# A change to a kernel

A Trainium2 kernel in Tile for eight cores. Each change is traced through the code before it is run; then its result is given, and at the end why.

## The inputs

From the reference program:

~~~python
kernel_name = 'mk_seq_postln_d1_jaxref_r4_12b041'
~~~

The reference program's inputs, by name, type and shape, before any split over the cores:

~~~text
L0_attn_x: bfloat16 [4, 1024, 512]
L0_attn_Wq: bfloat16 [512, 512]
L0_attn_Wk: bfloat16 [512, 32]
L0_attn_Wv: bfloat16 [512, 32]
L0_attn_Wo: bfloat16 [512, 512]
L0_attn_bo: bfloat16 [512]
L0_ffn_gate_w: bfloat16 [512, 1536]
L0_ffn_up_w: bfloat16 [512, 1536]
L0_ffn_down_w: bfloat16 [1536, 512]
L0_ffn_gate_scale: bfloat16 [1536]
L0_ffn_up_scale: bfloat16 [1536]
L0_ffn_down_scale: bfloat16 [512]
~~~

## The kernel

This version passes the check below. Lines that stand in the diff are not repeated here, as marked.

~~~python
from contextlib import ExitStack
import numpy as np
import ml_dtypes
import concourse.bass as bass
import concourse.tile as tile
from concourse import mybir
BF = mybir.dt.bfloat16
F32 = mybir.dt.float32
U16 = mybir.dt.uint16
ALU = mybir.AluOpType
ACT = mybir.ActivationFunctionType
AX = mybir.AxisListType
BIG = -1.0e9
GROUPS = [list(range(8))]
def input_shard_spec():
    return {
        "L0_attn_x": (("core_a", "core_b"), None, None),
        "L0_ffn_gate_w": ("core_a", ("core_b", "hbm")),
        "L0_ffn_up_w": ("core_a", ("core_b", "hbm")),
        "L0_ffn_down_w": (("core_b", "hbm"), "core_a"),
        "L0_ffn_gate_scale": (("core_b", "hbm"),),
        "L0_ffn_up_scale": (("core_b", "hbm"),),
        "L0_ffn_down_scale": ("core_a",),
    }
def _bf(a):
    return np.ascontiguousarray(np.asarray(a, np.float32).astype(ml_dtypes.bfloat16))
def _tables():
    pos = np.arange(-128, 1024).astype(np.float32)
    inv = np.exp(-np.log(np.float32(10000.0)) * (np.arange(0, 16, 2).astype(np.float32) / 16))
    th = pos[None, :] * inv.astype(np.float32)[:, None]
    cos = np.ones((32, 1152), np.float32)
    sin = np.zeros((32, 1152), np.float32)
    cos[0:8] = np.cos(th)
    cos[8:16] = np.cos(th)
    sin[0:8] = -np.sin(th)
    sin[8:16] = np.sin(th)
    cs = np.stack([np.tile(cos, (4, 1)), np.tile(sin, (4, 1))], axis=1)
    swap = np.zeros((128, 128), np.float32)
    for p in range(128):
        d = p % 32
        q = p + 8 if d < 8 else (p - 8 if d < 16 else p)
        swap[q, p] = 1.0
    ident = np.eye(128, dtype=np.float32)
# ... lines 44 to 85 stand in the diff
    nc = tc.nc
    out = outs[0]
    x = ins["L0_attn_x"]
    cs_np, fi_np, st_np, dy_np = _tables()
    cs_d = nc.inline_tensor(cs_np, name="cs_tab")
    fi_d = nc.inline_tensor(fi_np, name="fi_tab")
    st_d = nc.inline_tensor(st_np, name="st_tab")
    dy_d = nc.inline_tensor(dy_np, name="dy_tab")
    NST = st_np.shape[1]
    NDY = dy_np.shape[1] // 2
    pid = nc.sync.partition_id()
    half = pid % 2
# ... lines 98 to 104 stand in the diff
    ):
        nhalf = cp.tile([128, 1], F32, name="nhalf")
        nc.gpsimd.memset(nhalf[:], -0.5)
        warm = cp.tile([128, 1], F32, name="warm")
# ... lines 109 to 357 stand in the diff
            nc.vector.bn_aggr(mv[:], stt[:])
            ve = wp.tile([128, 1], F32, name="ve")
# ... lines 360 to 374 stand in the diff
            nc.scalar.copy(x1T[:, :, b * 128:(b + 1) * 128], pt[:])
        def ffn_h(ch):
            N = slice(256 * ch, 256 * ch + 256)
            for it in range(12):
                fp = psF.tile([128, 2, 256], F32, name="fp", tag="F")
                for m in range(2):
                    for c in range(4):
                        s = (c // 2) * 4 + it // 3
                        i0 = (it % 3) * 128
                        nc.tensor.matmul(fp[:, m, :], lhsT=wgv[:, s, m, c % 2, i0:i0 + 128], rhs=x1T[:, c, N],
                                         start=(c == 0), stop=(c == 3), skip_group_check=True)
                th = wp.tile([128, 256], F32, name="th")
                nc.scalar.activation(th[:], fp[:, 0, :], ACT.Tanh, scale=0.5)
                uu = wp.tile([128, 256], BF, name="uu")
                nc.scalar.copy(uu[:], fp[:, 1, :])
                gg = wp.tile([128, 256], BF, name="gg")
                nc.vector.scalar_tensor_tensor(gg[:], th[:], 1.0, fp[:, 0, :], op0=ALU.add, op1=ALU.mult)
                nc.vector.tensor_tensor(hT[:, it, N], gg[:], uu[:], op=ALU.mult)
        def ffn_out(b):
            yp = psA.tile([128, 512], F32, name="y2p", tag="A")
            nc.tensor.matmul(yp[:], lhsT=ident, rhs=x1[:, b, :], start=True, stop=False)
            for it in range(12):
                nc.tensor.matmul(yp[:].rearrange("p (a o) -> p a o", a=2), lhsT=hT[:, it, 128 * b:128 * b + 128],
# ... lines 398 to 423 stand in the diff
~~~

## The check

Each version is built for the chip and then run in the instruction-level simulator with its race detector on. The run must end, and the outputs must be finite and agree with the reference within bounds. A version can fail by a data race, a semaphore race, a deadlock, NaN or inf, wrong values, a read of memory that it has not written, or a refusal by the build. The simulator fills memory that was never written with NaN and refuses most reads of bytes that still belong to an earlier tile. Tile gives a tile its slot at its first write; tiles of one tag take their slots in the order in which the code first writes them, while other ready work may be reordered; a deadlock over slots is found when the kernel is built.

## Change 1, to the kernel above

~~~diff
--- before.py
+++ after.py
@@ -44,42 +44,43 @@
     r = np.arange(32)
     low = np.where(r[:, None] <= r[None, :], BIG, 0.0)
     high = np.where(r[:, None] > r[None, :], BIG, 0.0)
-    win = np.zeros((32, 160), np.float32)
-    win[:, 0:32] = low.T
-    win[:, 128:160] = high.T
-    win4 = np.tile(win, (4, 1))
-    win0 = np.zeros((2, 128, 4, 160), np.float32)
+    strips = np.tile(np.concatenate([low.T, high.T], axis=1), (4, 1))
+    win0 = np.zeros((2, 128, 160), np.float32)
     for h in range(2):
         for t in range(4):
-            w = win4.copy()
+            w = np.zeros((32, 160), np.float32)
+            w[:, 0:32] = low.T
+            w[:, 128:160] = high.T
             if h == 0:
                 w[:, : 128 - 32 * t] = BIG
-            win0[h, :, t] = w
-    trilow = np.tile(low, (4, 1))
-    trihigh = np.tile(high, (4, 1))
-    eye32 = np.tile(np.eye(32, dtype=np.float32), (4, 1))
-    selm = np.zeros((128, 4), np.float32)
-    for hp in range(4):
-        for g in range(4):
-            selm[32 * hp + g, g] = 1.0
-    selm0 = np.zeros((2, 128, 4, 5), np.float32)
-    for h in range(2):
-        selm0[h] = selm[:, :, None]
-        if h == 0:
-            for hp in range(4):
-                for t in range(4):
-                    for c in range(5):
-                        if c == 4 or c < 3 - t:
-                            selm0[h, 32 * hp + 4 + t, :, c] = BIG
-    mpad = np.zeros((128, 4, 32), np.float32)
+            win0[h, 32 * t:32 * t + 32] = w
+    mcon = np.zeros((128, 16), np.float32)
     for t in range(4):
-        mpad[32 * t:32 * t + 32, :, 4 + t] = 1.0
+        for j in range(16):
+            k = 16 * (t % 2) + j
+            mcon[32 * t:32 * t + 32, j] = high[k] if t < 2 else low[k]
+            if t == 0 and j == 0:
+                mcon[0:32, 0] = BIG
+    sel = np.zeros((128, 5, 128), np.float32)
+    for t in range(4):
+        sel[32 * t:32 * t + 16, t, :] = 1.0
+        sel[32 * t:32 * t + 16, 4, 32 * t:32 * t + 32] = 1.0
+        for k in range(1, 32):
+            sel[32 * (k // 16) + 16 + k % 16, t, 96 + k] = 1.0
+        for k in range(32):
+            sel[64 + 32 * (k // 16) + 16 + k % 16, 4, 32 * t + k] = 1.0
+    sel0 = np.stack([sel, sel])
+    for t in range(4):
+        for c in range(4):
+            if c < 3 - t:
+                sel0[0, 16, t, 32 * c:32 * c + 32] = 1.0
+    sel0[0, 16, 4, :] = 1.0
     blk = np.zeros((128, 4), np.float32)
     for t in range(4):
         blk[32 * t:32 * t + 32, t] = 1.0
-    first = np.concatenate([ident, swap], axis=1)
-    static = np.concatenate([win4, trilow, trihigh, eye32, selm, mpad.reshape(128, -1), blk], axis=1)
-    dyn = np.concatenate([win0.reshape(2, 128, -1), selm0.reshape(2, 128, -1)], axis=2)
+    first = np.concatenate([ident, swap, blk], axis=1)
+    static = np.concatenate([strips, mcon, sel.reshape(128, -1)], axis=1)
+    dyn = np.concatenate([win0, sel0.reshape(2, 128, -1)], axis=2)
     dyn = np.transpose(dyn, (1, 0, 2)).reshape(128, -1)
     return _bf(cs.reshape(128, -1)), _bf(first), _bf(static), _bf(dyn)
 def kernel(tc, ins, outs):
@@ -98,7 +99,7 @@
     with (
         tc.sbuf_pool(name="const", bufs=1) as cp,
         tc.sbuf_pool(name="work", bufs=2) as wp,
-        tc.psum_pool(name="psS", bufs=2) as psS,
+        tc.psum_pool(name="psS", bufs=4) as psS,
         tc.psum_pool(name="psA", bufs=2) as psA,
         tc.psum_pool(name="psF", bufs=2) as psF,
         ExitStack() as stack,
@@ -109,249 +110,214 @@
         nc.gpsimd.memset(warm[:], 1.0)
         warm2 = cp.tile([128, 1], F32, name="warm2")
         nc.gpsimd.tensor_tensor(warm2[:], warm[:], nhalf[:], op=ALU.pow)
+        warm3 = cp.tile([128, 1], F32, name="warm3")
+        nc.scalar.activation(warm3[:], warm[:], ACT.Exp)
+        xs = cp.tile([128, 5, 512], BF, name="xs")
+        x0 = x[0]
+        fi = cp.tile([128, 260], BF, name="fi")
+        nc.scalar.dma_start(out=fi[:], in_=fi_d[:, :])
         wraw = cp.tile([128, 2304], BF, name="wraw")
         nc.scalar.dma_start(out=wraw[:, 0:768].rearrange("p (c i) -> p c i", c=2),
                             in_=ins["L0_ffn_gate_w"].rearrange("(c p) i -> p c i", p=128))
         nc.scalar.dma_start(out=wraw[:, 768:1536].rearrange("p (c i) -> p c i", c=2),
                             in_=ins["L0_ffn_up_w"].rearrange("(c p) i -> p c i", p=128))
-        xs = cp.tile([128, 5, 512], BF, name="xs")
-        x0 = x[0]
+        scl = cp.tile([128, 1024], BF, name="scl")
+        nc.scalar.dma_start(out=scl[:, 0:384], in_=ins["L0_ffn_gate_scale"][:].partition_broadcast(128))
+        nc.scalar.dma_start(out=scl[:, 384:768], in_=ins["L0_ffn_up_scale"][:].partition_broadcast(128))
         nc.sync.dma_start(out=xs[:, 0, :], in_=x0[bass.ds(half * 384, 128), :])
         for k in range(2):
             nc.sync.dma_start(
                 out=xs[:, 1 + 2 * k:3 + 2 * k, :],
                 in_=x0[bass.ds(half * 512 + 256 * k, 256), :].rearrange("(n p) c -> p n c", p=128))
-        fi = cp.tile([128, 256], BF, name="fi")
-        nc.scalar.dma_start(out=fi[:], in_=fi_d[:, :])
         wk = cp.tile([128, 4, 32], BF, name="wk")
-        nc.scalar.dma_start(out=wk[:], in_=ins["L0_attn_Wk"].rearrange("(c p) o -> p c o", p=128))
+        nc.sync.dma_start(out=wk[:], in_=ins["L0_attn_Wk"].rearrange("(c p) o -> p c o", p=128))
         wq = cp.tile([128, 4, 512], BF, name="wq")
-        nc.scalar.dma_start(out=wq[:], in_=ins["L0_attn_Wq"].rearrange("(c p) o -> p c o", p=128))
+        nc.sync.dma_start(out=wq[:], in_=ins["L0_attn_Wq"].rearrange("(c p) o -> p c o", p=128))
         cs = cp.tile([128, 2, 640], BF, name="cs")
         nc.sync.dma_start(out=cs[:], in_=cs_d[:, :].rearrange("p (a t) -> p a t", a=2)[:, :, bass.ds(half * 512, 640)])
-        scl = cp.tile([128, 1024], BF, name="scl")
-        nc.scalar.dma_start(out=scl[:, 0:384], in_=ins["L0_ffn_gate_scale"][:].partition_broadcast(128))
-        nc.scalar.dma_start(out=scl[:, 384:768], in_=ins["L0_ffn_up_scale"][:].partition_broadcast(128))
-        wv = cp.tile([128, 4, 32], BF, name="wv")
-        nc.scalar.dma_start(out=wv[:], in_=ins["L0_attn_Wv"].rearrange("(c p) o -> p c o", p=128))
-        nc.scalar.dma_start(out=wraw[:, 1536:2304].rearrange("p (c i) -> p c i", c=3),
-                            in_=ins["L0_ffn_down_w"].rearrange("(c p) i -> p c i", p=128))
-        nc.scalar.dma_start(out=scl[:, 768:1024], in_=ins["L0_ffn_down_scale"][:].partition_broadcast(128))
+        dy = cp.tile([128, NDY], BF, name="dy")
+        nc.sync.dma_start(out=dy[:], in_=dy_d[:, bass.ds(half * NDY, NDY)])
         st = cp.tile([128, NST], BF, name="st")
         nc.sync.dma_start(out=st[:], in_=st_d[:, :])
-        dy = cp.tile([128, NDY], BF, name="dy")
-        nc.sync.dma_start(out=dy[:], in_=dy_d[:, bass.ds(half * NDY, NDY)])
+        nc.sync.dma_start(out=wraw[:, 1536:2304].rearrange("p (c i) -> p c i", c=3),
+                          in_=ins["L0_ffn_down_w"].rearrange("(c p) i -> p c i", p=128))
+        nc.sync.dma_start(out=scl[:, 768:1024], in_=ins["L0_ffn_down_scale"][:].partition_broadcast(128))
+        wv = cp.tile([128, 4, 32], BF, name="wv")
+        nc.sync.dma_start(out=wv[:], in_=ins["L0_attn_Wv"].rearrange("(c p) o -> p c o", p=128))
         wo = cp.tile([128, 4, 512], BF, name="wo")
         nc.sync.dma_start(out=wo[:], in_=ins["L0_attn_Wo"].rearrange("(c p) o -> p c o", p=128))
         bo = cp.tile([128, 512], BF, name="bo")
         nc.sync.dma_start(out=bo[:], in_=ins["L0_attn_bo"][:].partition_broadcast(128))
-        ident, swap = fi[:, 0:128], fi[:, 128:256]
-        o = 0
-        def take(n):
-            nonlocal o
-            r = st[:, o:o + n]
-            o += n
-            return r
-        win4, trilow, trihigh, eye32 = take(160), take(32), take(32), take(32)
-        selm_c = take(4)
-        mpad0 = take(128).rearrange("p (h s) -> p h s", h=4)
-        blk = take(4)
-        win0 = dy[:, 0:640].rearrange("p (t k) -> p t k", t=4)
-        selm = cp.tile([128, 4, 32], BF, name="selm")
-        selm0 = cp.tile([128, 4, 5, 32], BF, name="selm0")
-        mpads = []
+        ident, swap, blkb = fi[:, 0:128], fi[:, 128:256], fi[:, 256:260]
+        strips = st[:, 0:64].rearrange("p (a k) -> p a k", a=2)
+        mcon = st[:, 64:80]
+        sel = st[:, 80:720].rearrange("p (s k) -> p s k", s=5)
+        win0 = dy[:, 0:160]
+        sel0 = dy[:, 160:800].rearrange("p (s k) -> p s k", s=5)
+        blk = cp.tile([128, 4], F32, name="blk")
+        nc.vector.tensor_copy(blk[:], blkb)
         every = cp.tile([128, 4, 8, 512], BF, name="every")
+        wgu = cp.tile([128, 8, 1536], BF, name="wgu")
+        wdn = cp.tile([128, 8, 768], BF, name="wdn")
+        cc = stack.enter_context(tc.collective(replica_groups=GROUPS, shared_outs=[wgu[:], wdn[:], every[:]], sems=6))
+        xT = cp.tile([128, 4, 640], BF, name="xT")
+        def xpose(n):
+            pt = psA.tile([128, 4, 128], BF, name="pt", tag="A")
+            for c in range(4):
+                nc.tensor.transpose(pt[:, c, :], xs[:, n, c * 128:(c + 1) * 128], ident)
+            (nc.vector.tensor_copy if n % 2 else nc.scalar.copy)(xT[:, :, n * 128:(n + 1) * 128], pt[:])
+        def rope(dst, src_ps, cosv, sinv, shape):
+            n = int(np.prod(shape))
+            v = (lambda a: a) if len(shape) == 1 else (lambda a: a.rearrange("p (g t) -> p g t", g=shape[0]))
+            raw = wp.tile([128, n], BF, name=f"raw{n}")
+            nc.scalar.copy(raw[:], src_ps)
+            rp = psF.tile([128, 512], F32, name="rp", tag="F")
+            nc.tensor.matmul(rp[:, 0:n], lhsT=swap, rhs=raw[:], start=True, stop=True)
+            t1 = wp.tile([128, n], BF, name=f"t1{n}")
+            nc.vector.tensor_tensor(v(t1[:]), v(raw[:]), cosv, op=ALU.mult)
+            t2 = wp.tile([128, n], BF, name=f"t2{n}")
+            nc.vector.tensor_tensor(v(t2[:]), v(rp[:, 0:n]), sinv, op=ALU.mult)
+            nc.vector.tensor_tensor(dst, v(t1[:]), v(t2[:]), op=ALU.add)
+        wk4 = cp.tile([128, 4, 4, 32], BF, name="wk4")
+        kT = cp.tile([128, 640], BF, name="kT")
+        kTz = cp.tile([128, 4, 640], BF, name="kTz")
+        qT = cp.tile([128, 4, 4, 128], BF, name="qT")
+        va = cp.tile([128, 17, 33], BF, name="va")
+        vb = cp.tile([128, 4, 4, 33], BF, name="vb")
+        def kproj(a, n):
+            kp = psA.tile([128, 512], F32, name="kp", tag="A")
+            for c in range(4):
+                nc.tensor.matmul(kp[:, 0:n], lhsT=wk4[:, c].rearrange("p a b -> p (a b)"),
+                                 rhs=xT[:, c, a:a + n], start=(c == 0), stop=(c == 3))
+            rope(kT[:, a:a + n], kp[:, 0:n], cs[:, 0, a:a + n], cs[:, 1, a:a + n], (n,))
+            for h in range(4):
+                nc.vector.tensor_scalar(kTz[:, h, a:a + n], kT[:, a:a + n], blk[:, h:h + 1], None, op0=ALU.mult)
+        def qproj(b):
+            qp = psA.tile([128, 4, 128], F32, name="qp", tag="A")
+            s = slice(128 + 128 * b, 256 + 128 * b)
+            for g in range(4):
+                for c in range(4):
+                    nc.tensor.matmul(qp[:, g, :], lhsT=wq[:, c, g * 128:(g + 1) * 128], rhs=xT[:, c, s],
+                                     start=(c == 0), stop=(c == 3), skip_group_check=True)
+            bc = lambda a: a.unsqueeze(1).to_broadcast([128, 4, 128])
+            rope(qT[:, b], qp[:].rearrange("p g t -> p (g t)"), bc(cs[:, 0, s]), bc(cs[:, 1, s]), (4, 128))
+        def vproj(w0, w1):
+            vp = psA.tile([128, 9, 32], F32, name="vp", tag="A")
+            for w in range(w0, w1):
+                for c in range(4):
+                    nc.tensor.matmul(vp[:, w - w0, :], lhsT=xT[:, c, 32 * w:32 * w + 128], rhs=wv[:, c, :],
+                                     start=(c == 0), stop=(c == 3), skip_group_check=True)
+            nc.scalar.copy(va[:, w0:w1, 0:32], vp[:, 0:w1 - w0, :])
         wexp = cp.tile([128, 2304], BF, name="wexp")
         wsum = cp.tile([128, 2304], F32, name="wsum")
         wmag = cp.tile([128, 2304], BF, name="wmag")
         wrnd = cp.tile([128, 2304], BF, name="wrnd")
         wmine = cp.tile([128, 2304], BF, name="wmine")
-        scl_up = scl[:, 384:768]
-        wgu = cp.tile([128, 8, 1536], BF, name="wgu")
-        wdn = cp.tile([128, 8, 768], BF, name="wdn")
-        def quantize(a, n):
+        def quantize(a, n, m, c, eng):
             s = slice(a, a + n)
-            if a == 0:
-                nc.vector.tensor_scalar(scl_up, scl_up, 0.5, None, op0=ALU.mult)
+            sc = scl[:, 0:768] if a == 0 else scl[:, 768:1024]
             nc.vector.tensor_scalar(wexp[:, s].bitcast(U16), wraw[:, s].bitcast(U16), 0x7F80, None, op0=ALU.bitwise_and)
             nc.vector.tensor_scalar(wmag[:, s], wexp[:, s], 2.0 ** -6, 1.5 * 2.0 ** 20, op0=ALU.max, op1=ALU.mult)
-            nc.vector.tensor_tensor(wsum[:, s], wraw[:, s], wmag[:, s], op=ALU.add)
-            nc.vector.tensor_tensor(wrnd[:, s], wsum[:, s], wmag[:, s], op=ALU.subtract)
-            if a == 0:
-                nc.vector.tensor_tensor(
-                    wmine[:, s].rearrange("p (m c i) -> p m c i", m=2, c=2),
-                    wrnd[:, s].rearrange("p (m c i) -> p m c i", m=2, c=2),
-                    scl[:, 0:768].rearrange("p (m i) -> p m i", m=2).unsqueeze(2).to_broadcast([128, 2, 2, 384]),
-                    op=ALU.mult)
-            else:
-                nc.vector.tensor_tensor(
-                    wmine[:, s].rearrange("p (c i) -> p c i", c=3),
-                    wrnd[:, s].rearrange("p (c i) -> p c i", c=3),
-                    scl[:, 768:1024].unsqueeze(1).to_broadcast([128, 3, 256]),
-                    op=ALU.mult)
+            eng.tensor_tensor(wsum[:, s], wraw[:, s], wmag[:, s], op=ALU.add)
+            eng.tensor_tensor(wrnd[:, s], wsum[:, s], wmag[:, s], op=ALU.subtract)
+            v = lambda t: t[:, s].rearrange("p (m c i) -> p m c i", m=m, c=c)
+            eng.tensor_tensor(
+                v(wmine), v(wrnd),
+                sc.rearrange("p (m i) -> p m i", m=m).unsqueeze(2).to_broadcast([128, m, c, n // (m * c)]),
+                op=ALU.mult)
         def send_weights(k):
             a, n, dst = ((0, 1536, wgu), (1536, 768, wdn))[k]
             i = cc.remote_dma_broadcast_einops(dst[:], wmine[:, a:a + n], remote_sem=cc.sems[k], repeat="R p f -> S p R f")
             cc.wait_inc(cc.sems[k], i, acquire=[dst[:]])
-        cc = stack.enter_context(tc.collective(replica_groups=GROUPS, shared_outs=[wgu[:], wdn[:], every[:]], sems=6))
-        quantize(0, 1536)
+        nc.vector.tensor_scalar(scl[:, 384:768], scl[:, 384:768], 0.5, None, op0=ALU.mult)
+        quantize(0, 1536, 2, 2, nc.vector)
         send_weights(0)
-        xT = cp.tile([128, 4, 640], BF, name="xT")
-        for n in range(5):
-            pt = psA.tile([128, 4, 128], BF, name="pt", tag="A")
-            for c in range(4):
-                nc.tensor.transpose(pt[:, c, :], xs[:, n, c * 128:(c + 1) * 128], ident)
-            nc.scalar.copy(xT[:, :, n * 128:(n + 1) * 128], pt[:])
-        wk4 = cp.tile([128, 4, 4, 32], BF, name="wk4")
         nc.vector.tensor_copy(wk4[:], wk[:].unsqueeze(2).to_broadcast([128, 4, 4, 32]))
-        def rope(dst, src_ps, cosv, sinv, n, eng):
-            raw = wp.tile([128, n], BF, name=f"raw{n}")
-            nc.scalar.copy(raw[:], src_ps)
-            rp = psF.tile([128, 512], F32, name="rp", tag="F")
-            nc.tensor.matmul(rp[:, 0:n], lhsT=swap, rhs=raw[:], start=True, stop=True)
-            t1 = wp.tile([128, n], BF, name=f"t1{n}")
-            eng.tensor_tensor(t1[:], raw[:], cosv, op=ALU.mult)
-            t2 = wp.tile([128, n], BF, name=f"t2{n}")
-            nc.vector.tensor_tensor(t2[:], rp[:, 0:n], sinv, op=ALU.mult)
-            nc.vector.tensor_tensor(dst, t1[:], t2[:], op=ALU.add)
-        kT = cp.tile([128, 640], BF, name="kT")
-        for (a, n) in ((0, 128), (128, 512)):
-            kp = psA.tile([128, 512], F32, name="kp", tag="A")
-            for c in range(4):
-                nc.tensor.matmul(kp[:, 0:n], lhsT=wk4[:, c].rearrange("p a b -> p (a b)"),
-                                 rhs=xT[:, c, a:a + n], start=(c == 0), stop=(c == 3))
-            rope(kT[:, a:a + n], kp[:, 0:n], cs[:, 0, a:a + n], cs[:, 1, a:a + n], n, nc.vector)
-        qT = cp.tile([128, 4, 512], BF, name="qT")
-        for g in range(4):
-            qp = psA.tile([128, 512], F32, name="qp", tag="A")
-            for c in range(4):
-                nc.tensor.matmul(qp[:], lhsT=wq[:, c, g * 128:(g + 1) * 128], rhs=xT[:, c, 128:640],
-                                 start=(c == 0), stop=(c == 3))
-            rope(qT[:, g, :], qp[:], cs[:, 0, 128:640], cs[:, 1, 128:640], 512, nc.vector)
-        va = cp.tile([128, 17, 33], BF, name="va")
-        nc.gpsimd.memset(va[:, :, 32:33], 1.0)
-        for (w0, w1) in ((0, 9), (9, 17)):
-            vp = psA.tile([128, 9, 32], F32, name="vp", tag="A")
-            for w in range(w0, w1):
-                for c in range(4):
-                    nc.tensor.matmul(vp[:, w - w0, :], lhsT=xT[:, c, 32 * w:32 * w + 128], rhs=wv[:, c, :],
-                                     start=(c == 0), stop=(c == 3))
-            nc.scalar.copy(va[:, w0:w1, 0:32], vp[:, 0:w1 - w0, :])
-        quantize(1536, 768)
+        xpose(0)
+        xpose(1)
+        kproj(0, 256)
+        qproj(0)
+        for n in range(2, 5):
+            xpose(n)
+        quantize(1536, 768, 1, 3, nc.gpsimd)
         send_weights(1)
-        nc.gpsimd.tensor_copy(selm[:], selm_c.unsqueeze(2).to_broadcast([128, 4, 32]))
-        nc.gpsimd.tensor_copy(selm0[:].rearrange("p g c k -> p (g c) k"),
-                              dy[:, 640:660].unsqueeze(2).to_broadcast([128, 20, 32]))
-        vb = cp.tile([128, 4, 4, 33], BF, name="vb")
-        for t in range(4):
-            nc.gpsimd.tensor_scalar(vb[:, :, t, :], va[:, 0:16:4, :], blk[:, t:t + 1], None, op0=ALU.mult)
+        mpads = []
         for i in range(2):
-            mp = cp.tile([128, 4, 32], BF, name=f"mp{i}")
-            nc.gpsimd.tensor_copy(mp[:], mpad0)
+            mp = cp.tile([128, 16, 32], BF, name=f"mp{i}")
+            nc.gpsimd.memset(mp[:, :, 0:16], 0.0)
+            nc.gpsimd.tensor_copy(mp[:, :, 16:32], mcon.unsqueeze(1).to_broadcast([128, 16, 16]))
             mpads.append(mp)
+        xb = cp.tile([128, 4, 512], BF, name="xb")
         wgv = wgu[:].rearrange("p s (m c i) -> p s m c i", m=2, c=2)
         wdv = wdn[:].rearrange("p s (c i) -> p s c i", c=3)
-        OT = cp.tile([128, 4, 512], BF, name="OT")
+        OT = cp.tile([128, 4, 4, 4, 32], BF, name="OT")
         x1T = cp.tile([128, 4, 512], BF, name="x1T")
         x1 = cp.tile([128, 4, 512], BF, name="x1")
         hT = cp.tile([128, 12, 512], BF, name="hT")
-        mTs = {}
-        def mm(out, lhsT, rhs, h, c, start=False, stop=False):
-            P = slice(32 * h, 32 * h + 32)
-            nc.tensor.matmul(out, lhsT=lhsT(P), rhs=rhs(P), start=start, stop=stop,
-                             tile_position=(32 * h, 32 * c), skip_group_check=True)
+        Ds = {}
         def attn_max(b):
             mp = mpads[b % 2]
-            for gp in range(2):
-                for hp in range(2):
-                    S = psS.tile([128, 2, 512], F32, name="S", tag="S")
-                    Sv = S[:, :, 0:320].rearrange("p h (g k) -> p h g k", g=2)
-                    for g in range(2):
+            mpf = mp[:].rearrange("p h s -> p (h s)")
+            for i0 in range(0, 16, 3):
+                nh = min(3, 16 - i0)
+                S = psS.tile([128, 512], F32, name="S", tag="S")
+                Sv = S[:, 0:160 * nh].rearrange("p (h k) -> p h k", h=nh)
+                if b == 0:
+                    nc.tensor.matmul(Sv, lhsT=ident, rhs=win0.unsqueeze(1).to_broadcast([128, nh, 160]),
+                                     start=True, stop=False, skip_group_check=True)
+                else:
+                    nc.tensor.matmul(
+                        S[:, 0:160 * nh].rearrange("p (h a k) -> p h a k", h=nh, k=32)[:, :, 0:5:4, :], lhsT=ident,
+                        rhs=strips.unsqueeze(1).to_broadcast([128, nh, 2, 32]),
+                        start=True, stop=False, skip_group_check=True)
+                for i in range(i0, i0 + nh):
+                    g, h = i // 4, i % 4
+                    for t in range(4):
+                        w0 = 128 * b + 32 * t
+                        nc.tensor.matmul(Sv[32 * t:32 * t + 32, i - i0, :], lhsT=qT[:, b, g, 32 * t:32 * t + 32],
+                                         rhs=kTz[:, h, w0:w0 + 160], start=False, stop=(i == i0 + nh - 1),
+                                         tile_position=(0, 32 * t), skip_group_check=True)
+                nc.vector.tensor_reduce(mpf[:, 33 * i0:33 * (i0 + nh - 1) + 1:33], Sv, axis=AX.X, op=ALU.max, negate=True)
+            D = wp.tile([128, 16, 32], BF, name="D")
+            nc.vector.transpose(D[:].rearrange("p h q -> p (h q)"), mpf)
+            Ds[b] = D
+        def attn_out(b):
+            Df = Ds[b][:].rearrange("p h q -> p (h q)")
+            pm = wp.tile([128, 5, 512], BF, name="pm")
+            sl = sel0 if b == 0 else sel
+            for u in (4, 0, 1, 2, 3):
+                T = psS.tile([128, 512], F32, name="T", tag="S")
+                Tv = T[:].rearrange("p (g h q) -> p g h q", g=4, h=4)
+                nc.tensor.matmul(T[:], lhsT=sl[:, u, :], rhs=Df, start=True, stop=False, skip_group_check=True)
+                for h in range(4):
+                    if u < 4:
+                        w0 = 128 * b + 32 * u
+                        nc.tensor.matmul(Tv[:, :, h, :], lhsT=kTz[:, h, w0 + 32:w0 + 160],
+                                         rhs=qT[:, b, :, 32 * u:32 * u + 32], start=False, stop=(h == 3),
+                                         skip_group_check=True)
+                    else:
                         for t in range(4):
                             w0 = 128 * b + 32 * t
-                            for h2 in range(2):
-                                mm(Sv[32 * t:32 * t + 32, h2, g, :],
-                                   lambda P: qT[P, 2 * gp + g, w0:w0 + 32], lambda P: kT[P, w0:w0 + 160],
-                                   2 * hp + h2, t, start=(g == 0))
-                    for g in range(2):
-                        for t in range(4):
-                            for h2 in range(2):
-                                o_ = Sv[32 * t:32 * t + 32, h2, g, :]
-                                if b == 0:
-                                    mm(o_, lambda P: eye32[P, :], lambda P: win0[P, t, :], 2 * hp + h2, t, stop=True)
-                                else:
-                                    mm(o_.rearrange("p (a k) -> p a k", k=32)[:, 0:5:4, :], lambda P: eye32[P, :],
-                                       lambda P: win4[P, :].rearrange("p (a k) -> p a k", k=32)[:, 0:5:4, :],
-                                       2 * hp + h2, t, stop=True)
-                    nc.vector.tensor_reduce(mp[:, 2 * hp:2 * hp + 2, 2 * gp:2 * gp + 2], Sv, axis=AX.X, op=ALU.max,
-                                            negate=True)
-            mtp = psA.tile([128, 128], BF, name="mtp", tag="A")
-            nc.tensor.transpose(mtp[:], mp[:].rearrange("p h s -> p (h s)"), ident)
-            mT = wp.tile([128, 128], BF, name="mT")
-            nc.scalar.copy(mT[:], mtp[:])
-            mTs[b] = mT
-        def attn_out(b):
-            mT = mTs[b]
-            pm = wp.tile([128, 5, 4, 4, 32], BF, name="pm")
+                            nc.tensor.matmul(Tv[32 * t:32 * t + 32, :, h, :], lhsT=kTz[:, h, w0:w0 + 32],
+                                             rhs=qT[:, b, :, 32 * t:32 * t + 32], start=False, stop=(h == 3),
+                                             tile_position=(0, 32 * t), skip_group_check=True)
+                nc.scalar.activation(pm[:, u, :], T[:], ACT.Exp, scale=32.0 ** -0.5)
             for tp in range(2):
-                nt = 3 - tp
-                for hp in range(2):
-                    T = psS.tile([128, 2, 512], F32, name="T", tag="S")
-                    Tv = T[:, :, 0:128 * nt].rearrange("p h (t g q) -> p h t g q", t=nt, g=4)
-                    H = range(2 * hp, 2 * hp + 2)
-                    for t2 in range(2):
-                        w0 = 128 * b + 64 * tp + 32 * t2
-                        for c in range(4):
-                            for h in H:
-                                mm(Tv[32 * c:32 * c + 32, h - 2 * hp, t2, :, :],
-                                   lambda P: kT[P, w0 + 32 + 32 * c:w0 + 64 + 32 * c], lambda P: qT[P, :, w0:w0 + 32],
-                                   h, c, start=(t2 == 0))
-                    if tp == 0:
-                        for t in range(4):
-                            w0 = 128 * b + 32 * t
-                            for h in H:
-                                mm(Tv[32 * t:32 * t + 32, h - 2 * hp, 2, :, :],
-                                   lambda P: kT[P, w0:w0 + 32], lambda P: qT[P, :, w0:w0 + 32], h, t)
-                        for t in range(4):
-                            for h in H:
-                                mm(Tv[32 * t:32 * t + 32, h - 2 * hp, 2, :, :], lambda P: eye32[P, :],
-                                   lambda P: trilow[P, :].unsqueeze(1).to_broadcast([32, 4, 32]), h, t)
-                    for h in H:
-                        mm(T[96:128, h - 2 * hp, 0:256].rearrange("p (a q) -> p a q", q=32), lambda P: eye32[P, :],
-                           lambda P: trihigh[P, :].unsqueeze(1).to_broadcast([32, 8, 32]), h, 3)
-                    for g in range(4):
-                        for c in range(4):
-                            for h in H:
-                                mm(Tv[32 * c:32 * c + 32, h - 2 * hp, 0:2, g, :],
-                                   lambda P: selm0[P, g, c, :] if b == 0 else selm[P, g, :],
-                                   lambda P: mT[P, 64 * tp:64 * tp + 64].rearrange("p (t q) -> p t q", t=2), h, c,
-                                   stop=(g == 3))
-                        if tp == 0:
-                            for t in range(4):
-                                for h in H:
-                                    mm(Tv[32 * t:32 * t + 32, h - 2 * hp, 2, g, :],
-                                       lambda P: selm0[P, g, 4, :] if b == 0 else selm[P, g, :],
-                                       lambda P: mT[P, 32 * t:32 * t + 32], h, t, stop=(g == 3))
-                    nc.scalar.activation(
-                        pm[:, 3 * tp:3 * tp + nt, :, 2 * hp:2 * hp + 2, :].rearrange("p t g h q -> p h (t g) q"),
-                        T[:, :, 0:128 * nt].rearrange("p h (a q) -> p h a q", q=32), ACT.Exp, scale=32.0 ** -0.5)
                 ov = psA.tile([128, 8, 33], F32, name="ov", tag="A")
                 for t2 in range(2):
                     t = 2 * tp + t2
                     for g in range(4):
-                        nc.tensor.matmul(ov[:, 4 * t2 + g, :], lhsT=pm[:, 3 * tp + t2, g].rearrange("p h q -> p (h q)"),
+                        nc.tensor.matmul(ov[:, 4 * t2 + g, :], lhsT=pm[:, t, 128 * g:128 * g + 128],
                                          rhs=va[:, 4 * b + t + 1, :], start=True, stop=False, skip_group_check=True)
-                        nc.tensor.matmul(ov[:, 4 * t2 + g, :], lhsT=pm[:, 2, g].rearrange("p h q -> p (h q)"),
+                        nc.tensor.matmul(ov[:, 4 * t2 + g, :], lhsT=pm[:, 4, 128 * g:128 * g + 128],
                                          rhs=vb[:, b, t, :], start=False, stop=True, skip_group_check=True)
                 rz = wp.tile([128, 8, 1], F32, name="rz")
                 nc.vector.reciprocal(rz[:], ov[:, :, 32:33])
                 on = wp.tile([128, 8, 32], BF, name="on")
                 nc.vector.tensor_tensor(on[:], ov[:, :, 0:32], rz[:].to_broadcast([128, 8, 32]), op=ALU.mult)
-                c0 = 128 * b + 64 * tp
-                for t2 in range(2):
-                    nc.vector.transpose(OT[:, :, c0 + 32 * t2:c0 + 32 * t2 + 32],
-                                        on[:, 4 * t2:4 * t2 + 4, :])
-        def layernorm(src_ps, dst, eng):
+                nc.vector.transpose(OT[:, b, 2 * tp:2 * tp + 2].rearrange("p t g q -> p (t g q)"),
+                                    on[:].rearrange("p a d -> p (a d)"))
+        def layernorm(src_ps, dst, on_act):
             stt = wp.tile([128, 6], F32, name="stt")
             nc.vector.bn_stats(stt[:], src_ps)
             mv = wp.tile([128, 2], F32, name="mv")
@@ -360,15 +326,19 @@
             nc.gpsimd.tensor_scalar(ve[:], mv[:, 1:2], 1e-5, None, op0=ALU.add)
             rs = wp.tile([128, 1], F32, name="rs")
             nc.gpsimd.tensor_tensor(rs[:], ve[:], nhalf[:], op=ALU.pow)
-            nc.vector.tensor_scalar(dst, src_ps, mv[:, 0:1], rs[:], op0=ALU.subtract, op1=ALU.mult)
+            if on_act:
+                nb = wp.tile([128, 1], F32, name="nb")
+                nc.gpsimd.tensor_scalar(nb[:], mv[:, 0:1], rs[:], -1.0, op0=ALU.mult, op1=ALU.mult)
+                nc.scalar.activation(dst, src_ps, ACT.Identity, bias=nb[:], scale=rs[:])
+            else:
+                nc.vector.tensor_scalar(dst, src_ps, mv[:, 0:1], rs[:], op0=ALU.subtract, op1=ALU.mult)
         def outproj(b):
             yp = psA.tile([128, 512], F32, name="yp", tag="A")
-            nc.tensor.matmul(yp[:], lhsT=ident, rhs=xs[:, 1 + b, :], start=True, stop=False)
-            nc.tensor.matmul(yp[:], lhsT=ident, rhs=bo[:], start=False, stop=False)
+            nc.tensor.matmul(yp[:], lhsT=ident, rhs=xb[:, b, :], start=True, stop=False)
             for g in range(4):
-                nc.tensor.matmul(yp[:], lhsT=OT[:, g, 128 * b:128 * b + 128], rhs=wo[:, g, :],
+                nc.tensor.matmul(yp[:], lhsT=OT[:, b, :, g, :], rhs=wo[:, g, :],
                                  start=False, stop=(g == 3))
-            layernorm(yp[:], x1[:, b, :], nc.vector)
+            layernorm(yp[:], x1[:, b, :], True)
             pt = psA.tile([128, 4, 128], BF, name="pt2", tag="A")
             for c in range(4):
                 nc.tensor.transpose(pt[:, c, :], x1[:, b, c * 128:(c + 1) * 128], ident)
@@ -398,26 +368,39 @@
                                  rhs=wdv[:, it // 3::4, it % 3, :],
                                  start=False, stop=(it == 11))
             ob = wp.tile([128, 512], BF, name="ob")
-            layernorm(yp[:], ob[:], nc.vector)
+            layernorm(yp[:], ob[:], False)
             i = cc.remote_dma_broadcast_einops(every[:, b], ob[:], remote_sem=cc.sems[2 + b], repeat="R p f -> S p R f")
             cc.wait_inc(cc.sems[2 + b], i, acquire=[every[:, b]])
             (nc.sync if b % 2 else nc.scalar).dma_start(
                 out=out[:, :, :].rearrange("n s f -> (n s) f").rearrange("(r b p) f -> b p r f", r=8, b=4)[b], in_=every[:, b])
         attn_max(0)
+        kproj(256, 384)
+        qproj(1)
+        nc.gpsimd.memset(va[:, :, 32:33], 1.0)
+        vproj(0, 9)
+        for t in range(4):
+            nc.vector.tensor_scalar(vb[:, 0:2, t, :], va[:, 0:8:4, :], blk[:, t:t + 1], None, op0=ALU.mult)
         attn_max(1)
+        for b in range(4):
+            nc.gpsimd.tensor_tensor(xb[:, b, :], xs[:, 1 + b, :], bo[:], op=ALU.add)
         attn_out(0)
+        qproj(2)
+        vproj(9, 17)
+        for t in range(4):
+            nc.vector.tensor_scalar(vb[:, 2:4, t, :], va[:, 8:16:4, :], blk[:, t:t + 1], None, op0=ALU.mult)
         attn_max(2)
+        outproj(0)
         attn_out(1)
-        outproj(0)
         outproj(1)
+        qproj(3)
         attn_max(3)
         attn_out(2)
+        outproj(2)
         attn_out(3)
+        outproj(3)
         ffn_h(0)
         ffn_out(0)
         ffn_out(1)
-        outproj(2)
-        outproj(3)
         ffn_h(1)
         ffn_out(2)
         ffn_out(3)
~~~

### Trace

1. The diff, hunk by hunk.
 - `_tables`: `strips`, `win0` [2,128,160], `mcon`, `sel`, `sel0`; `first` gains `blk`.
 - Pools: `psS` goes to four bufs.
 - Loads: queues and order change; `fi` is 260 wide; `blk` becomes an F32 tile; the collective opens earlier.
 - Helpers `xpose`, `kproj`, `qproj`, `vproj`; new `kTz`; `qT`, `OT` reshaped; `quantize` takes an engine.
 - Attention: `S` and `T` shrink to one bank; `mp` is [128,16,32]; `D` comes from a vector transpose.
 - `layernorm` gains an ACT form; `outproj` reads `xb`.
 - Tail: calls are interleaved anew.

2. Table widths. `first` is 128+128+4 = 260, as `fi`. `static` is 64+16+640 = 720, and the slices 0:64, 64:80, 80:720 cover it. `dyn` is 160+640 = 800 per half; `NDY` becomes 800, matching `dy[:, 160:800]`. All agree.

3. PSUM space. `S` and `T` are 512 fp32, one bank; four slots, plus two of `psA` and two of `psF`, make 8 banks. The largest `Sv` is 3*160 = 480 columns, inside one bank.

4. SBUF in bytes per partition. Constants: `every`, `wgu`, `wdn` 69632; `wraw` through `wmine` 32256; `xs`, `xT`, `kTz` 15360; `hT` 12288; `wq`, `wo`, `qT`, `OT`, `x1`, `x1T`, `xb` 28672; `cs` 2560, `scl` 2048, `mp` pair 2048, `dy` 1600, `st` 1440, `kT` 1280, `va` 1152, `vb` 1056, `wk4` and `bo` 2048, `fi` 544, `wk` and `wv` 512, five small tiles 160. Sum 174656. Work, two slots each: rope 13824, `pm` 10240, `D` 2048, `th` 2048, `ob` 2048, `uu`, `gg`, `on` 3072, small 384; sum 33664. Total 208320. The Trainium skill's SBUF page gives about 208 KiB usable, so about 4,500 bytes remain.

5. Does `attn_max` rely on stale PSUM? For b=1 the strip matmul with `start=True` writes only column blocks 0 and 4 of each head; the q·k matmuls then use `start=False` over all 160 columns. The Trainium skill's PSUM page says the first flag clears the bits of the whole bank in the written quadrants, and a later write overwrites where a bit is clear. The strip matmul covers all four quadrants, so blocks 1 to 3 are overwritten and blocks 0 and 4 accumulate. Closed by `start=True, stop=False` over partitions 0-127.

6. Are the matmul shapes legal? `lhsT=qT[:, b, g, 32 * t:32 * t + 32]` is K=128, M=32 at `tile_position=(0, 32 * t)`, output partitions 32t. Only column tiles differ, and the row tile is always the full one, so no two row tiles share a bank. The last trip has i0=15, nh=1: 160 columns, and `mpf[:, 495:496:33]` is one element.

7. Does `D` carry the right numbers? Head i lands at `mp[:, i, i]`, because 33i = 32i+i. The memset zeroes columns 0:16 and the copy fills 16:32, so all 512 columns are written. The 32×32 transpose gives `D[32t+j, i, q] = mp[32t+q, i, j]`: the negated max if j==i, otherwise zero, for j<16, and `mcon[32t+q, j-16]` above.

8. Does `sel` rebuild bias and mask? For u=t, rows 32t..32t+15 sum to the negated max of head i on every output key. Key k=17 of the last block picks row 32+16+1 = 49, which holds `high[17]` over q: causal. k=0 is skipped, and `high[0]` has no masked entry, so row 16 is free for BIG. For u=4, k=31 picks row 64+32+16+15 = 127, holding `low[31]`. In `sel0`, row 16 goes to c < 3-t, where keys 32+32t+32c are below 128, and to all of u=4. This equals the old `selm0` condition.

9. Heads through `kTz`. `kTz[:, h]` is `kT` times `blk[:, h:h+1]`, exact 0 or 1, so contraction over 128 partitions keeps only head h. T columns are (g h q), and `pm[:, u, 128 * g:128 * g + 128]` is (h q), the partition order `ov` needs. The final transpose maps block (t, g) to `OT[:, b, t, g, q]` with partitions (h d); `OT[:, b, :, g, :]` is 128 columns (t q) against `wo[:, g, :]`. Consistent.

10. Is anything read before its write? `attn_max(0)` reads `kTz` to 96+160 = 256, written by `kproj(0, 256)` after `xpose(0)`, `xpose(1)`. `attn_max(1)` reaches 384, after `kproj(256, 384)`, which fills 256..640. `vproj(0, 9)` reads to 384; `attn_out(1)` needs `va` 5..8 and `vb` 1, whose source is `va` 4. `vproj(9, 17)` and `vb[:, 2:4]` from `va` 8 and 12 precede `attn_out(2)`. The ones column is memset before `vb`. Each `qproj(b)` precedes `attn_max(b)`; the `xb` loop precedes `outproj(0)`.

11. Slots. `D` has two: D0 is read by `attn_out(0)` before `attn_max(2)` writes D2; D1 by `attn_out(1)` before `attn_max(3)`. `T` is released after its Exp; `pm` has two slots and one use per block. `outproj` ends `yp` before `pt2` needs more than two slots. No cycle over `A` appears.

12. `quantize`: first call m=2, c=2, width 384; second m=1, c=3, width 256, both matching `v`. The halved up scale precedes the first call. GpSimd operands are all SBUF; its fp32 `wsum` keeps the rounding step. Sends precede their waits on separate semaphores, as the increments and `acquire` lists stay.

13. `layernorm` on ACT: nb = -mean*rs, then rs*x+nb; `nb` and `rs` are F32 [128,1], and `mv` is SBUF, so GpSimd may read it. Is `xb` a precision risk? It rounds x+bo once to bf16, where formerly the sum stayed in fp32 PSUM: relative error at most about 2^-8, comparable to the bf16 `x1` that follows. The check's bounds are not printed, so a small doubt remains.

14. Weighing. No certain fault was met. The riskiest new access is the accumulation onto a partly written `S` bank, closed by the whole-bank clear of the strip matmul's `start=True`. SBUF fits with about 4,500 bytes, and the extra rounding is small. The forecast is a pass.

Verdict before the run: it passes the check (chance of passing: 82 in 100).

### Result

The version was refused by the build.

~~~text
AssertionError: matmul: the stationary operand (lhsT) lowers to [[2048, 128], [128, 4], [1, 32]], which must be a [K, M] pattern with exactly one free dimension (got 3 dims including the partition dim); slice or rearrange lhsT so its free dims merge (the compiler back end: "RHS AP can only have one free dimension")
~~~

## Trying a fix

The message refuses a stationary operand [[2048, 128], [128, 4], [1, 32]]. The tile `OT` of change 1 is [128, 4, 4, 4, 32], so its row is 4*4*4*32 = 2048 elements. The transpose fills it as (b, t, g, q), where t steps 4*32 = 128. `lhsT=OT[:, b, :, g, :]` in `outproj` fixes g and keeps four t of step 128 and 32 q of step 1. These do not merge, and step 9 checked only that they number 128. A repair that keeps one matmul per g must put t next to q. A regrouped view of the same bytes cannot do that, so here the transpose is to store (b, g, t, q), for instance one t at a time, with g stepping 128 in the output as the passing version let it step 512. The other printed stationary operands each have one free dimension once merged, `wk4[:, c]` included.

~~~diff
--- before.py
+++ after.py
@@ -316,6 +316,7 @@
                 on = wp.tile([128, 8, 32], BF, name="on")
                 nc.vector.tensor_tensor(on[:], ov[:, :, 0:32], rz[:].to_broadcast([128, 8, 32]), op=ALU.mult)
-                nc.vector.transpose(OT[:, b, 2 * tp:2 * tp + 2].rearrange("p t g q -> p (t g q)"),
-                                    on[:].rearrange("p a d -> p (a d)"))
+                for t2 in range(2):
+                    nc.vector.transpose(OT[:, b, :, 2 * tp + t2, :],
+                                        on[:, 4 * t2:4 * t2 + 4, :])
         def layernorm(src_ps, dst, on_act):
             stt = wp.tile([128, 6], F32, name="stt")
@@ -337,5 +338,5 @@
             nc.tensor.matmul(yp[:], lhsT=ident, rhs=xb[:, b, :], start=True, stop=False)
             for g in range(4):
-                nc.tensor.matmul(yp[:], lhsT=OT[:, b, :, g, :], rhs=wo[:, g, :],
+                nc.tensor.matmul(yp[:], lhsT=OT[:, b, g].rearrange("p t q -> p (t q)"), rhs=wo[:, g, :],
                                  start=False, stop=(g == 3))
             layernorm(yp[:], x1[:, b, :], True)
~~~

`OT[:, b, g]` is now four runs of 32 at step 32, which merge into 128 columns of step 1 in (t q) order. Each transpose takes the four g blocks of one t and writes them 128 apart, a form the passing version used. `OT` keeps its size, so the SBUF total stays. The risk is a second fault hidden by the build's refusal: the numbers through `sel`, the slots of tag `A`, or the rounding in `xb`. None showed in the recount. Chance of passing: 80 in 100.

The patched version passed the check.

The run confirms the patch for the check, not on a chip: the build accepts `OT[:, b, g]` as `lhsT`, and the outputs agree with the reference. It cures the fault by storing t next to q. It gives up the single transpose per `tp`: for each `tp`, `attn_out` now issues two transposes of 128 columns each, 16 over the four values of `b` in place of 8. The two hunks were run only together.

## Why change 1 failed

The rule comes from the build's message: the free axes of a stationary operand must merge into one. Two neighbouring axes that each count more than one element merge only where the outer step equals the inner count times the inner step. With g stored between t and q, fixing g leaves a gap that no view of the slice removes.

Before the change the lines were protected by the layout: `OT[:, g, 128 * b:128 * b + 128]` was 128 contiguous columns.

On a chip. The build refuses this version, so no program exists and nothing reaches a chip.

The trace in hindsight. Step 9 went wrong. It wrote "`OT[:, b, :, g, :]` is 128 columns (t q) against `wo[:, g, :]`. Consistent.", counting elements without working out the steps. Its mapping of values was right; only the form of the operand was not. Step 6, which asked about matmul legality, examined only the `attn_max` operands and never reached `outproj`.

Step 3 allots two banks to `psF`, and that is right: `fp` is 2*256 fp32, one bank. Step 8 calls `high[0]` empty of masked entries, which holds because 0 > q is never true. Step 13's doubt about `xb` closes for the check, since the patched version keeps those lines and its outputs were within the bounds.

To carry over. When a change reshapes a tile that feeds a matmul as `lhsT`, write out the step and count of each remaining axis of the slice and check that the free axes merge into one; a matching element count does not show it.
